# A change to a kernel

A Trainium2 kernel in raw Bass. Each change is traced through the code before it is run; then its result is given, and at the end why.

## The inputs

From the reference program:

~~~python
kernel_name = 'mk_hybrid_d1_jaxref_r8_91c56b'
~~~

The reference program's inputs, by name, type and shape:

~~~text
L0_attn_a_x: float32 [16, 256, 128]
L0_attn_a_W_attn: float32 [128, 384]
L0_attn_a_W_proj: float32 [128, 128]
L0_attn_b_W_in: float32 [128, 512]
L0_attn_b_conv_w: float32 [4, 1, 256]
L0_attn_b_conv_b: float32 [256]
L0_attn_b_W_x: float32 [256, 96]
L0_attn_b_W_dt: float32 [64, 256]
L0_attn_b_b_dt: float32 [256]
L0_attn_b_A_log: float32 [256, 16]
L0_attn_b_D: float32 [256]
L0_attn_b_W_out: float32 [256, 128]
L0_ffn_w_freq_real: float32 [128, 128]
L0_ffn_w_freq_imag: float32 [128, 128]
L0_ffn_bias: float32 [128]
~~~

## The kernel

This version passes the check below.

~~~python
from contextlib import ExitStack
import numpy as np
import concourse.bass as bass
from concourse import mybir
F32 = mybir.dt.float32
BF16 = mybir.dt.bfloat16
ALU = mybir.AluOpType
ACT = mybir.ActivationFunctionType
AX = mybir.AxisListType
P = 128
B, T, C = 16, 256, 128
TT = T // P
NH, HS, NL = 16, 8, 64
NP = NH // 2
POOLED = T // NL
NITER = 6
ZC = NL + HS
VC = HS + 1
DI, DT = 256, 2
NS, RK, KC = 16, 64, 4
NQ = 4
NU = DT * NS // NQ
EPS = 1e-5
LN_MOST = 2.0 ** 62
TAB = {}
_at = 0
for _name, _n in (("ident", P), ("halfones", P), ("cos", P), ("sin", P), ("nsin", P), ("icos", P),
                  ("insin", P), ("headmask", 4), ("part1", 1), ("part2", 1), ("eps", 1), ("one", 1)):
    TAB[_name] = (_at, _at + _n)
    _at += _n
TABW = _at
def shape_tables():
    tab = np.zeros((P, TABW), np.float32)
    p = np.arange(P)
    angle = 2 * np.pi * (np.outer(p, p) % C) / C
    def put(name, a):
        tab[:, TAB[name][0]:TAB[name][1]] = a
    put("ident", np.eye(P))
    put("halfones", (p[:, None] // NL == p[None, :] // NL))
    put("cos", np.cos(angle))
    put("sin", np.sin(angle))
    put("nsin", -np.sin(angle))
    put("icos", np.cos(angle) / C)
    put("insin", -np.sin(angle) / C)
    put("headmask", (p[:, None] // HS % 4 == np.arange(4)[None, :]) / POOLED)
    put("part1", -(p[:, None] // NS >= 1).astype(np.float32))
    put("part2", -(p[:, None] // NS >= 2).astype(np.float32))
    put("eps", EPS)
    put("one", 1.0)
    pick = np.zeros((3 * NS, NS, P), np.float32)
    for r in range(3 * NS):
        pick[r, r % NS, :] = 1.0
    return tab, pick.reshape(3 * NS, NS * P)
class Link:
    def __init__(self, sem, per_batch):
        self.sem, self.per_batch = sem, per_batch
    def start(self, b):
        self.base, self.n = b * self.per_batch, 0
    def __call__(self, eng, ins):
        self.n += 1
        ins.then_inc(self.sem, 1)
        eng.wait_ge(self.sem, self.base + self.n)
def hybrid_layer_kernel(nc, x, W_attn, W_proj, W_in, conv_w, conv_b, W_x, W_dt, b_dt, A_log, D, W_out,
                        w_re, w_im, bias, tab, pick, out):
    ctx = ExitStack()
    with ctx:
        def sb(name, shape, dt=F32):
            return ctx.enter_context(nc.sbuf_tensor(name, shape, dt))
        def sem(name):
            return ctx.enter_context(nc.semaphore(name))
        tb = sb("tb", [P, TABW])
        pick_f = sb("pick_f", [3 * NS, NS * P])
        pick_s = sb("pick_s", [3 * NS, NS, P], BF16)
        wqkv = sb("wqkv", [P, 3 * C])
        wproj = sb("wproj", [P, C])
        win = sb("win", [P, 2 * DI])
        convw_b = sb("convw_b", [P, KC, DI])
        wconv = sb("wconv", [P, KC, DI])
        convb = sb("convb", [P, DT])
        nconvb = sb("nconvb", [P, DT])
        wx = sb("wx", [P, DT, RK + 2 * NS])
        wx3 = sb("wx3", [P, DT, 2, 3, NS])
        wdt = sb("wdt", [RK, DI])
        bdt = sb("bdt", [P, DT])
        negA = sb("negA", [P, DT, NS])
        dskip = sb("dskip", [P, DT])
        wout = sb("wout", [P, DT, C])
        wre = sb("wre", [P, P])
        wim = sb("wim", [P, P])
        fT = sb("fT", [P, 2, P])
        ffnM = sb("ffnM", [P, P])
        bias_b = sb("bias_b", [P, C])
        def const(name):
            return tb[:, TAB[name][0]:TAB[name][1]]
        ident = const("ident")
        xin = sb("xin", [P, TT, C])
        a_st = sb("a_st", [P, TT, 6])
        pause = sb("pause", [P, 1])
        a_mv = sb("a_mv", [P, TT, 2])
        a_rs = sb("a_rs", [P, 4, TT])
        a_xn = sb("a_xn", [P, TT, C])
        a_xT = sb("a_xT", [P, T])
        qkT = sb("qkT", [P, 2, T])
        v1 = sb("v1", [P, TT, NH, VC])
        lm = sb("lm", [P, 2, NL])
        qz = sb("qz", [P, 4, NL])
        kz = sb("kz", [P, 4, NL])
        klu = sb("klu", [P, NL])
        nmaxL = sb("nmaxL", [P, TT * NH])
        EL = sb("EL", [P, 4, TT, 4 * NL])
        ELT = sb("ELT", [P, TT, NP, P])
        nmaxN = sb("nmaxN", [P, NP])
        EN = sb("EN", [P, NP, T])
        ENT = sb("ENT", [P, TT, NP, P])
        nmaxK = sb("nmaxK", [P, NP])
        Ks = sb("Ks", [P, NP, NL])
        sumK = sb("sumK", [P, NP])
        rsumK = sb("rsumK", [P, NP])
        den = sb("den", [P, NP])
        rden = sb("rden", [P, NP])
        Kbd = sb("Kbd", [P, NP, P])
        rsumN = sb("rsumN", [P, NP])
        wv = sb("wv", [P, NP, HS])
        Yz = sb("Yz", [P, NP, ZC])
        Hz = sb("Hz", [P, NP, ZC])
        Mr = sb("Mr", [P, NP, ZC])
        Ybd = sb("Ybd", [P, NP, P])
        Abd = sb("Abd", [P, NP, P])
        zp = sb("zp", [P, NP, 2 * VC])
        rsumL = sb("rsumL", [P, TT * NH])
        yat = sb("yat", [P, TT, NH, HS])
        yT = sb("yT", [P, T])
        x1 = sb("x1", [P, TT, C])
        x1b = sb("x1b", [P, TT, C])
        x2 = sb("x2", [P, TT, C])
        m_st = sb("m_st", [P, TT, 6])
        m_mv = sb("m_mv", [P, TT, 2])
        m_rs = sb("m_rs", [P, 4, TT])
        m_xn = sb("m_xn", [P, TT, C])
        xpT = sb("xpT", [P, KC - 1 + T])
        f_xT = sb("f_xT", [P, T])
        gate = sb("gate", [P, 2, DT, T])
        u = sb("u", [P, DT, T])
        sres = sb("sres", [P, DT, T])
        dlr = sb("dlr", [RK, T])
        bc = sb("bc", [3 * NS, 2, T])
        bch = sb("bch", [3 * NS, 2, T], BF16)
        bcs = sb("bcs", [3 * NS, 2, T], BF16)
        spa = sb("spa", [P, DT, T])
        spp = sb("spp", [P, DT, T])
        delta = sb("delta", [P, DT, T])
        du = sb("du", [P, DT, T])
        c_sb = sb("c_sb", [P, NS, T])
        dA = sb("dA", [P, 2, NQ, T])
        dBu = sb("dBu", [P, 2, NQ, T])
        hst = sb("hst", [P, 2, NQ, T])
        hc = sb("hc", [P, 2, NQ, T])
        ym = sb("ym", [P, DT, T])
        x3 = sb("x3", [P, TT, C])
        x3b = sb("x3b", [P, TT, C])
        x4 = sb("x4", [P, TT, C])
        PA = ctx.enter_context(nc.psum_tensor("PA", [P, 4, 512], F32))
        PM = ctx.enter_context(nc.psum_tensor("PM", [P, 4, 512], F32))
        names = """weights_in tables_in x_in x_out
            pick_cast convw_ready nconvb_ready wx3_ready negA_ready zeros_ready fT_ps fT_sb ffnM_ps ffnM_sb
            a_var a_rs0 a_xn_ready a_xT_ps a_xT_ready qk_ps qk_ready v_ps v_ready lm_ready
            K_ps K_sub K_exp K_ready L_ps L_sub L_exp LT_ps LT_act LT_dve
            N_ps N_max N_exp NT_ps NT_act NT_dve Kbd_ready cy_ps nv_ps Y_ready w_ready z0_ps z_ready
            Ybd_ready sq_ps A_bd M_ready cube_ps YZ_ready zp_ready
            y_ps y_ready yT_ps yT_ready proj_ps x1_ready x1b_ready
            f1_var f1_rs0 f1_xn_ready f1_xT_ps f1_xT_ready f1_ps x2_ready
            m_var m_rs0 m_xn_ready m_xT_ps m_xT_ready in_ps gate_exp gate_cut gate_ready u_ready
            dbl_ps dlr_ready bc_hi bc_ready dt_ps abs_read sp_ready delta_ready du_ready
            b_ps c_ps c_ready dA_ready dBu_ready h_ready hc_ready y_acc ym_ready out_ps x3_ready x3b_ready
            f2_var f2_rs0 f2_xn_ready f2_xT_ps f2_xT_ready f2_ps x4_ready
            dve_a dve_m act_a act_m filled expA""".split()
        S = {n: sem(n) for n in names}
        NW = 15
        dve_a, dve_m = Link(S["dve_a"], 19), Link(S["dve_m"], 14)
        act_a, act_m = Link(S["act_a"], 2), Link(S["act_m"], 4)
        block = ctx.enter_context(nc.Block())
        @block.sync
        def _(sp):
            def load_x(b):
                sp.dma_start(xin[:, :, :], x[bass.ds(b, 1), :, :].rearrange("b (t p) c -> p (b t) c", p=P)
                             ).then_inc(S["x_in"], 16)
            def store(b):
                sp.wait_ge(S["x4_ready"], b + 1)
                sp.dma_start(out[bass.ds(b, 1), :, :].rearrange("b (t p) c -> p (b t) c", p=P), x4[:, :, :]
                             ).then_inc(S["x_out"], 16)
            sp.dma_start(tb[:, :], tab).then_inc(S["tables_in"], 16)
            load_x(0)
            sp.dma_start(pick_f[:, :], pick).then_inc(S["weights_in"], 16)
            sp.dma_start(wqkv[:, :], W_attn).then_inc(S["weights_in"], 16)
            sp.dma_start(wproj[:, :], W_proj).then_inc(S["weights_in"], 16)
            sp.dma_start(wre[:, :], w_re).then_inc(S["weights_in"], 16)
            sp.dma_start(wim[:, :], w_im).then_inc(S["weights_in"], 16)
            sp.dma_start(win[:, :], W_in).then_inc(S["weights_in"], 16)
            sp.dma_start(convw_b[:, :, :], conv_w.rearrange("k a d -> a k d").broadcast_to([P, KC, DI])
                         ).then_inc(S["weights_in"], 16)
            sp.dma_start(convb[:, :], conv_b.rearrange("(t p) -> p t", p=P),
                         allow_slow_non_contiguous=True).then_inc(S["weights_in"], 16)
            sp.dma_start(wx[:, :, :], W_x.rearrange("(t p) r -> p t r", p=P)).then_inc(S["weights_in"], 16)
            sp.dma_start(wdt[:, :], W_dt).then_inc(S["weights_in"], 16)
            sp.dma_start(bdt[:, :], b_dt.rearrange("(t p) -> p t", p=P),
                         allow_slow_non_contiguous=True).then_inc(S["weights_in"], 16)
            sp.dma_start(negA[:, :, :], A_log.rearrange("(t p) n -> p t n", p=P)).then_inc(S["weights_in"], 16)
            sp.dma_start(dskip[:, :], D.rearrange("(t p) -> p t", p=P),
                         allow_slow_non_contiguous=True).then_inc(S["weights_in"], 16)
            sp.dma_start(wout[:, :, :], W_out.rearrange("(t p) c -> p t c", p=P)).then_inc(S["weights_in"], 16)
            sp.dma_start(bias_b[:, :], bias.rearrange("(a c) -> a c", a=1).broadcast_to([P, C])
                         ).then_inc(S["weights_in"], 16)
            with sp.Fori(1, B) as i:
                sp.wait_ge(S["x1_ready"], i)
                load_x(i)
                store(i - 1)
            store(B - 1)
            sp.wait_ge(S["x_out"], 16 * B)
        @block.tensor
        def _(pe):
            pe.wait_ge(S["tables_in"], 16)
            pe.wait_ge(S["weights_in"], 16 * NW)
            pe.matmul(PM[:, 0, 0:P], wre[:, :], const("cos"), start=True, stop=False)
            pe.matmul(PM[:, 0, 0:P], wim[:, :], const("sin"), start=False, stop=True)
            pe.matmul(PM[:, 0, P:2 * P], wim[:, :], const("cos"), start=True, stop=False)
            pe.matmul(PM[:, 0, P:2 * P], wre[:, :], const("nsin"), start=False, stop=True
                      ).then_inc(S["fT_ps"], 1)
            pe.wait_ge(S["fT_sb"], 1)
            pe.matmul(PM[:, 1, 0:P], fT[:, 0, :], const("icos"), start=True, stop=False)
            pe.matmul(PM[:, 1, 0:P], fT[:, 1, :], const("insin"), start=False, stop=True
                      ).then_inc(S["ffnM_ps"], 1)
            def turn(src, bank, done):
                for t in range(TT):
                    mm = pe.transpose(bank[:, t * P:(t + 1) * P], src[:, t, :], ident)
                mm.then_inc(done, 1)
            def front(b):
                pe.wait_ge(S["a_xn_ready"], b + 1)
                turn(a_xn, PA[:, 0, :], S["a_xT_ps"])
                pe.wait_ge(S["a_xT_ready"], b + 1)
                pe.matmul(PA[:, 1, 0:T], wqkv[:, 0:C], a_xT[:, :], start=True, stop=True)
                pe.matmul(PA[:, 1, T:2 * T], wqkv[:, C:2 * C], a_xT[:, :], start=True, stop=True
                          ).then_inc(S["qk_ps"], 1)
                for t in range(TT):
                    mm = pe.matmul(PA[:, 2, t * C:(t + 1) * C], a_xT[:, t * P:(t + 1) * P],
                                   wqkv[:, 2 * C:3 * C], start=True, stop=True)
                mm.then_inc(S["v_ps"], 1)
            def scores_L(b):
                pe.wait_ge(S["lm_ready"], b + 1)
                pe.wait_ge(S["v_ready"], b + 1)
                for t in range(TT):
                    for g in range(4):
                        mm = pe.matmul(PA[:, g, t * T:(t + 1) * T],
                                       qkT[32 * g:32 * g + 32, 0, t * P:(t + 1) * P],
                                       kz[32 * g:32 * g + 32, :, :], start=True, stop=True)
                mm.then_inc(S["L_ps"], 1)
            def scores_K(b):
                pe.wait_ge(S["LT_act"], b + 1)
                pe.wait_ge(S["LT_dve"], b + 1)
                for jp in range(2):
                    for g in range(4):
                        mm = pe.matmul(PA[:, g, jp * NL:(jp + 1) * NL],
                                       qz[32 * g:32 * g + 32, 2 * jp:2 * jp + 2, :],
                                       klu[32 * g:32 * g + 32, :], start=True, stop=True)
                mm.then_inc(S["K_ps"], 1)
            def scores_N(b):
                pe.wait_ge(S["K_sub"], b + 1)
                for jp in range(2):
                    for g in range(4):
                        mm = pe.matmul(PA[:, g, jp * T:(jp + 1) * T],
                                       qz[32 * g:32 * g + 32, 2 * jp:2 * jp + 2, :],
                                       qkT[32 * g:32 * g + 32, 1, :], start=True, stop=True)
                mm.then_inc(S["N_ps"], 1)
            def turn_L(b):
                pe.wait_ge(S["L_exp"], b + 1)
                for t in range(TT):
                    for p in range(NP):
                        mm = pe.transpose(PA[:, 2 * t + p // 4, p % 4 * P:(p % 4 + 1) * P],
                                          EL[:, p // 2, t, p % 2 * P:(p % 2 + 1) * P], ident)
                    mm.then_inc(S["LT_ps"], 1)
            def turn_N(b):
                pe.wait_ge(S["N_exp"], b + 1)
                for t in range(TT):
                    for p in range(NP):
                        mm = pe.transpose(PA[:, 2 * t + p // 4, p % 4 * P:(p % 4 + 1) * P],
                                          EN[:, p, t * P:(t + 1) * P], ident)
                    mm.then_inc(S["NT_ps"], 1)
            def inverse_start(b):
                pe.wait_ge(S["Kbd_ready"], b + 1)
                pe.wait_ge(S["NT_act"], b + 1)
                pe.matmul(PA[:, 0, :], const("halfones"), Ks[:, :, :], start=True, stop=True)
                for p in range(NP):
                    mm = pe.matmul(PA[:, 1, p * NL:(p + 1) * NL], Kbd[:, p, :], Ks[:, p, :],
                                   start=True, stop=True)
                mm.then_inc(S["cy_ps"], 1)
                pe.wait_ge(S["NT_dve"], b + 1)
                for p in range(NP):
                    for t in range(TT):
                        mm = pe.matmul(PA[:, 2, p * 2 * VC:(p + 1) * 2 * VC], ENT[:, t, p, :],
                                       v1[:, t, 2 * p:2 * p + 2, :], start=(t == 0), stop=(t == TT - 1))
                mm.then_inc(S["nv_ps"], 1)
                pe.wait_ge(S["w_ready"], b + 1)
                for p in range(NP):
                    mm = pe.matmul(PA[:, 3, p * HS:(p + 1) * HS], Kbd[:, p, :], wv[:, p, :],
                                   start=True, stop=True)
                mm.then_inc(S["z0_ps"], 1)
            def inverse_step(b, j):
                last = j == NITER - 1
                if j == 0:
                    pe.wait_ge(S["z_ready"], b + 1)
                for e in range(2):
                    pe.wait_ge(S["Ybd_ready"], b * 2 * NITER + 2 * j + e + 1)
                    for p in range(4):
                        q = 4 * e + p
                        mm = pe.matmul(PA[:, e, p * P:p * P + ZC], Ybd[:, q, :], Yz[:, q, :],
                                       start=True, stop=True)
                    mm.then_inc(S["sq_ps"], 1)
                for e in range(2):
                    pe.wait_ge(S["A_bd"], b * 2 * NITER + 2 * j + e + 1)
                    pe.wait_ge(S["M_ready"], b * 2 * NITER + 2 * j + e + 1)
                    c0 = NL if last else 0
                    for p in range(4):
                        q = 4 * e + p
                        mm = pe.matmul(PA[:, 2 + e, p * P + c0:p * P + ZC], Abd[:, q, :], Mr[:, q, c0:ZC],
                                       start=True, stop=True)
                    mm.then_inc(S["cube_ps"], 1)
            def attend(b):
                pe.wait_ge(S["zp_ready"], b + 1)
                for t in range(TT):
                    for p in range(NP):
                        at = (t * NP + p) * 2 * VC
                        mm = pe.matmul(PA[:, 0, at:at + 2 * VC], ELT[:, t, p, :], zp[:, p, :],
                                       start=True, stop=True)
                mm.then_inc(S["y_ps"], 1)
                pe.wait_ge(S["y_ready"], b + 1)
                turn(yat[:, :, :, :].rearrange("p t h d -> p t (h d)"), PA[:, 1, :], S["yT_ps"])
                pe.wait_ge(S["yT_ready"], b + 1)
                for t in range(TT):
                    mm = pe.matmul(PA[:, 2, t * C:(t + 1) * C], yT[:, t * P:(t + 1) * P], wproj[:, :],
                                   start=True, stop=True)
                mm.then_inc(S["proj_ps"], 1)
            def fourier(b, xn, bank_t, xT, bank_y, xn_ready, xT_ps, xT_ready, done):
                pe.wait_ge(xn_ready, b + 1)
                turn(xn, bank_t, xT_ps)
                pe.wait_ge(xT_ready, b + 1)
                for t in range(TT):
                    mm = pe.matmul(bank_y[:, t * C:(t + 1) * C], xT[:, t * P:(t + 1) * P], ffnM[:, :],
                                   start=True, stop=True)
                mm.then_inc(done, 1)
            def fourier1(b):
                fourier(b, a_xn, PA[:, 0, :], a_xT, PA[:, 1, :],
                        S["f1_xn_ready"], S["f1_xT_ps"], S["f1_xT_ready"], S["f1_ps"])
            def mamba_front(b):
                pe.wait_ge(S["m_xn_ready"], b + 1)
                turn(m_xn, PM[:, 0, :], S["m_xT_ps"])
                pe.wait_ge(S["m_xT_ready"], b + 1)
                for d in range(DT):
                    for k in range(KC):
                        pe.matmul(PM[:, 1, d * T:(d + 1) * T], wconv[:, k, d * P:(d + 1) * P],
                                  xpT[:, k:k + T], start=(k == 0), stop=(k == KC - 1))
                for d in range(DT):
                    mm = pe.matmul(PM[:, 2, d * T:(d + 1) * T], win[:, DI + d * P:DI + (d + 1) * P],
                                   xpT[:, KC - 1:KC - 1 + T], start=True, stop=True)
                mm.then_inc(S["in_ps"], 1)
                pe.wait_ge(S["u_ready"], b + 1)
                for d in range(DT):
                    pe.matmul(PM[0:RK, 0, 0:T], wx[:, d, 0:RK], u[:, d, :], start=(d == 0), stop=(d == DT - 1))
                for s in range(2):
                    for d in range(DT):
                        mm = pe.matmul(PM[0:3 * NS, 3, s * T:(s + 1) * T],
                                       wx3[:, d, s, :, :], u[:, d, :],
                                       start=(d == 0), stop=(d == DT - 1))
                mm.then_inc(S["dbl_ps"], 1)
                pe.wait_ge(S["dlr_ready"], b + 1)
                for d in range(DT):
                    mm = pe.matmul(PM[:, 1, d * T:(d + 1) * T], wdt[:, d * P:(d + 1) * P], dlr[:, :],
                                   start=True, stop=True)
                mm.then_inc(S["dt_ps"], 1)
                pe.wait_ge(S["bc_ready"], b + 1)
                pe.wait_ge(S["delta_ready"], b + 1)
            def spread_bc(b, q):
                if q > 0:
                    pe.wait_ge(S["dBu_ready"], b * NU + DT * q)
                for h in range(NQ // 2):
                    for n in range(2):
                        mm = pe.matmul(PM[:, h, n * T:(n + 1) * T], pick_s[:, NQ * q + 2 * h + n, :],
                                       bcs[:, 0, :], start=True, stop=True)
                mm.then_inc(S["b_ps"], 1)
                for h in range(NQ // 2):
                    if q > 0 or h > 0:
                        pe.wait_ge(S["c_ready"], b * NS // 2 + 2 * q + h)
                    for n in range(2):
                        mm = pe.matmul(PM[:, 2, n * T:(n + 1) * T], pick_s[:, NQ * q + 2 * h + n, :],
                                       bcs[:, 1, :], start=True, stop=True)
                    mm.then_inc(S["c_ps"], 1)
            def sum_states(b, k):
                d = k % DT
                pe.wait_ge(S["hc_ready"], b * NU + k + 1)
                for n in range(NQ):
                    mm = pe.matmul(PM[:, 3, d * T:(d + 1) * T], ident, hc[:, k % 2, n, :],
                                   start=(k == 0 and n == 0), stop=(k >= NU - DT and n == NQ - 1),
                                   skip_group_check=True)
                mm.then_inc(S["y_acc"], 1)
            def mamba_out(b):
                pe.wait_ge(S["ym_ready"], b + 1)
                for t in range(TT):
                    for d in range(DT):
                        mm = pe.matmul(PM[:, 0, t * C:(t + 1) * C], ym[:, d, t * P:(t + 1) * P],
                                       wout[:, d, :], start=(d == 0), stop=(d == DT - 1))
                mm.then_inc(S["out_ps"], 1)
                fourier(b, m_xn, PM[:, 1, :], f_xT, PM[:, 2, :],
                        S["f2_xn_ready"], S["f2_xT_ps"], S["f2_xT_ready"], S["f2_ps"])
            def attention(b, unit):
                front(b)
                scores_L(b)
                unit(0)
                turn_L(b)
                scores_K(b)
                scores_N(b)
                unit(1)
                turn_N(b)
                inverse_start(b)
                for j in range(NITER):
                    inverse_step(b, j)
                    unit(2 + j)
            def mamba_unit(b, k):
                if k % DT == 0:
                    spread_bc(b, k // DT)
                if k > 0:
                    sum_states(b, k - 1)
            pe.wait_ge(S["ffnM_sb"], 1)
            pe.wait_ge(S["pick_cast"], 1)
            pe.wait_ge(S["convw_ready"], 1)
            pe.wait_ge(S["wx3_ready"], 1)
            pe.wait_ge(S["zeros_ready"], 1)
            attention(0, lambda k: None)
            attend(0)
            fourier1(0)
            with pe.Fori(1, B) as i:
                mamba_front(i - 1)
                attention(i, lambda k: mamba_unit(i - 1, k))
                sum_states(i - 1, NU - 1)
                mamba_out(i - 1)
                attend(i)
                fourier1(i)
            mamba_front(B - 1)
            for k in range(NU):
                mamba_unit(B - 1, k)
            sum_states(B - 1, NU - 1)
            mamba_out(B - 1)
        @block.scalar
        def _(act):
            def copy(dst, src, scale=1.0):
                return act.activation(dst, src, ACT.Copy, scale=scale)
            def first_rstd(b, link, mv, rs, var, done):
                act.wait_ge(var, b + 1)
                link(act, act.activation(rs[:, 0, :], mv[:, :, 1], ACT.Ln, bias=const("eps")))
                act.activation(rs[:, 1, :], rs[:, 0, :], ACT.Exp, scale=-0.5).then_inc(done, 1)
            act.wait_ge(S["weights_in"], 16 * NW)
            act.wait_ge(S["tables_in"], 16)
            act.activation(negA[:, :, :], negA[:, :, :], ACT.Exp).then_inc(S["expA"], 1)
            act.wait_ge(S["expA"], 1)
            act.activation(negA[:, :, :], negA[:, :, :], ACT.Copy, scale=-1.0).then_inc(S["negA_ready"], 1)
            act.activation(pick_s[:, :, :], pick_f[:, :].rearrange("p (n m) -> p n m", m=P), ACT.Copy
                           ).then_inc(S["pick_cast"], 1)
            act.wait_ge(S["fT_ps"], 1)
            copy(fT[:, :, :], PM[:, 0, 0:2 * P].rearrange("p (a m) -> p a m", m=P)).then_inc(S["fT_sb"], 1)
            act.wait_ge(S["ffnM_ps"], 1)
            copy(ffnM[:, :], PM[:, 1, 0:P]).then_inc(S["ffnM_sb"], 1)
            act.wait_ge(S["negA_ready"], 1)
            act.wait_ge(S["nconvb_ready"], 1)
            act.wait_ge(S["zeros_ready"], 1)
            def front(b):
                act_a.start(b)
                first_rstd(b, act_a, a_mv, a_rs, S["a_var"], S["a_rs0"])
                act.wait_ge(S["a_xT_ps"], b + 1)
                copy(a_xT[:, :], PA[:, 0, 0:T]).then_inc(S["a_xT_ready"], 1)
                act.wait_ge(S["qk_ps"], b + 1)
                copy(qkT[:, :, :], PA[:, 1, :].rearrange("p (a t) -> p a t", a=2)).then_inc(S["qk_ready"], 1)
                act.wait_ge(S["L_sub"], b + 1)
                act.activation(EL[:, :, :, :], EL[:, :, :, :], ACT.Exp).then_inc(S["L_exp"], 1)
            def lifted_L(b):
                act.wait_ge(S["LT_ps"], b * TT + 1)
                copy(ELT[:, 0, :, :], PA[:, 0:2, :].rearrange("p a (q m) -> p (a q) m", m=P)
                     ).then_inc(S["LT_act"], 1)
                act.wait_ge(S["K_sub"], b + 1)
                act.activation(Ks[:, :, :], Ks[:, :, :], ACT.Exp).then_inc(S["K_exp"], 1)
                act.wait_ge(S["N_max"], b + 1)
                for p in range(NP):
                    ins = act.activation(EN[:, p, :], PA[:, p // 2, p % 2 * T:(p % 2 + 1) * T], ACT.Exp,
                                         bias=nmaxN[:, p:p + 1])
                ins.then_inc(S["N_exp"], 1)
            def inverse_start(b):
                act.wait_ge(S["NT_ps"], b * TT + 1)
                copy(ENT[:, 0, :, :], PA[:, 0:2, :].rearrange("p a (q m) -> p (a q) m", m=P)
                     ).then_inc(S["NT_act"], 1)
            def inverse_step(b, j):
                for e in range(2):
                    act.wait_ge(S["M_ready"], b * 2 * NITER + 2 * j + e + 1)
                    for s in range(2):
                        h = slice(s * NL, (s + 1) * NL)
                        ins = copy(Abd[h, 4 * e:4 * e + 4, s * NL:(s + 1) * NL],
                                   PA[h, e, :].rearrange("p (q m) -> p q m", m=P)[:, :, 0:NL], 0.25)
                    ins.then_inc(S["A_bd"], 1)
            def attend(b):
                act.wait_ge(S["yT_ps"], b + 1)
                copy(yT[:, :], PA[:, 1, 0:T]).then_inc(S["yT_ready"], 1)
                first_rstd(b, act_a, a_mv, a_rs, S["f1_var"], S["f1_rs0"])
                act.wait_ge(S["f1_xT_ps"], b + 1)
                copy(a_xT[:, :], PA[:, 0, 0:T]).then_inc(S["f1_xT_ready"], 1)
            def mamba_front(b):
                act_m.start(b)
                first_rstd(b, act_m, m_mv, m_rs, S["m_var"], S["m_rs0"])
                act.wait_ge(S["m_xT_ps"], b + 1)
                copy(xpT[:, KC - 1:KC - 1 + T], PM[:, 0, 0:T]).then_inc(S["m_xT_ready"], 1)
                act.wait_ge(S["in_ps"], b + 1)
                for d in range(DT):
                    act.activation(gate[:, 0, d, :], PM[:, 1, d * T:(d + 1) * T], ACT.Exp,
                                   scale=-1.0, bias=nconvb[:, d:d + 1])
                act.activation(gate[:, 1, :, :], PM[:, 2, :].rearrange("p (d t) -> p d t", t=T), ACT.Exp,
                               scale=-1.0).then_inc(S["gate_exp"], 1)
                act.wait_ge(S["gate_cut"], b + 1)
                link = act_m
                link(act, act.activation(gate[:, :, :, :], gate[:, :, :, :], ACT.Ln, bias=const("one")))
                act.activation(gate[:, :, :, :], gate[:, :, :, :], ACT.Exp, scale=-1.0
                               ).then_inc(S["gate_ready"], 1)
                act.wait_ge(S["dbl_ps"], b + 1)
                copy(dlr[:, :], PM[0:RK, 0, 0:T]).then_inc(S["dlr_ready"], 1)
                copy(bc[:, :, :], PM[0:3 * NS, 3, :].rearrange("p (s t) -> p s t", t=T))
                copy(bch[:, :, :], PM[0:3 * NS, 3, :].rearrange("p (s t) -> p s t", t=T)
                     ).then_inc(S["bc_hi"], 1)
                act.wait_ge(S["dt_ps"], b + 1)
                for d in range(DT):
                    ins = act.activation(spa[:, d, :], PM[:, 1, d * T:(d + 1) * T], ACT.Abs,
                                         bias=bdt[:, d:d + 1])
                ins.then_inc(S["abs_read"], 1)
                act.wait_ge(S["abs_read"], b + 1)
                link(act, act.activation(spa[:, :, :], spa[:, :, :], ACT.Exp, scale=-1.0))
                act.activation(spa[:, :, :], spa[:, :, :], ACT.Ln, bias=const("one")).then_inc(S["sp_ready"], 1)
                act.wait_ge(S["delta_ready"], b + 1)
            def mamba_unit(b, k):
                d, q = k % DT, k // DT
                if k >= 2:
                    act.wait_ge(S["h_ready"], b * NU + k - 1)
                for n in range(NQ):
                    ins = act.activation(dA[:, k % 2, n, 1:T], delta[:, d, 1:T], ACT.Exp,
                                         scale=negA[:, d, NQ * q + n:NQ * q + n + 1])
                ins.then_inc(S["dA_ready"], 1)
                if d == 0:
                    for h in range(NQ // 2):
                        act.wait_ge(S["c_ps"], b * NS // 2 + 2 * q + h + 1)
                        copy(c_sb[:, NQ * q + 2 * h:NQ * q + 2 * h + 2, :],
                             PM[:, 2, :].rearrange("p (n t) -> p n t", t=T)).then_inc(S["c_ready"], 1)
            def mamba_out(b):
                first_rstd(b, act_m, m_mv, m_rs, S["f2_var"], S["f2_rs0"])
                act.wait_ge(S["f2_xT_ps"], b + 1)
                copy(f_xT[:, :], PM[:, 1, 0:T]).then_inc(S["f2_xT_ready"], 1)
            def attention(b, unit):
                front(b)
                unit(0)
                lifted_L(b)
                unit(1)
                inverse_start(b)
                for j in range(NITER):
                    inverse_step(b, j)
                    unit(2 + j)
            attention(0, lambda k: None)
            attend(0)
            with act.Fori(1, B) as i:
                mamba_front(i - 1)
                attention(i, lambda k: mamba_unit(i - 1, k))
                mamba_out(i - 1)
                attend(i)
            mamba_front(B - 1)
            for k in range(NU):
                mamba_unit(B - 1, k)
            mamba_out(B - 1)
        @block.gpsimd
        def _(pool):
            pool.memset(Abd[:, :, :], 0.0)
            pool.memset(zp[:, :, :], 0.0)
            pool.memset(dA[:, :, :, :], 0.0)
            pool.memset(xpT[:, :], 0.0)
            pool.memset(v1[:, :, :, :], 1.0).then_inc(S["filled"], 1)
            pool.wait_ge(S["filled"], 1)
            pool.memset(zp[0:NL, :, HS], 1.0)
            pool.memset(zp[NL:P, :, VC + HS], 1.0).then_inc(S["zeros_ready"], 1)
            def block_diagonal(dst, src):
                n = src.shape[1]
                mask = const("halfones").rearrange("p (s m) -> p s m", m=NL)
                return pool.tensor_tensor(dst.rearrange("p q (s m) -> p q s m", m=NL),
                                          src[:, :, 0:NL].unsqueeze(2).broadcast_to([P, n, 2, NL]),
                                          mask.unsqueeze(1).broadcast_to([P, n, 2, NL]), ALU.mult)
            def inverse_start(b):
                pool.wait_ge(S["K_ready"], b + 1)
                block_diagonal(Kbd[:, :, :], Ks[:, :, :]).then_inc(S["Kbd_ready"], 1)
                pool.wait_ge(S["Y_ready"], b + 1)
                for e in range(2):
                    block_diagonal(Ybd[:, 4 * e:4 * e + 4, :], Yz[:, 4 * e:4 * e + 4, :]
                                   ).then_inc(S["Ybd_ready"], 1)
            def inverse_step(b, j):
                if j < NITER - 1:
                    for e in range(2):
                        pool.wait_ge(S["YZ_ready"], b * 2 * (NITER - 1) + 2 * j + e + 1)
                        block_diagonal(Ybd[:, 4 * e:4 * e + 4, :], Yz[:, 4 * e:4 * e + 4, :]
                                       ).then_inc(S["Ybd_ready"], 1)
            def biased(b, dst, src, ready, done):
                pool.wait_ge(ready, b + 1)
                pool.tensor_tensor(dst[:, :, :], src[:, :, :], bias_b[:, :].unsqueeze(1).broadcast_to([P, TT, C]),
                                   ALU.add).then_inc(done, 1)
            def mamba_front(b):
                pool.wait_ge(S["delta_ready"], b + 1)
                pool.tensor_tensor(du[:, :, :], delta[:, :, :], u[:, :, :], ALU.mult).then_inc(S["du_ready"], 1)
            def mamba_unit(b, k):
                d, q = k % DT, k // DT
                pool.wait_ge(S["h_ready"], b * NU + k + 1)
                pool.wait_ge(S["c_ready"], b * NS // 2 + 2 * q + 2)
                if k >= 2:
                    pool.wait_ge(S["y_acc"], b * NU + k - 1)
                pool.tensor_tensor(hc[:, k % 2, :, :], hst[:, k % 2, :, :], c_sb[:, NQ * q:NQ * (q + 1), :],
                                   ALU.mult).then_inc(S["hc_ready"], 1)
            def attention(b, unit):
                unit(0)
                unit(1)
                inverse_start(b)
                for j in range(NITER):
                    inverse_step(b, j)
                    unit(2 + j)
            pool.wait_ge(S["weights_in"], 16 * NW)
            pool.wait_ge(S["tables_in"], 16)
            attention(0, lambda k: None)
            biased(0, x1b, x1, S["x1_ready"], S["x1b_ready"])
            with pool.Fori(1, B) as i:
                mamba_front(i - 1)
                attention(i, lambda k: mamba_unit(i - 1, k))
                biased(i - 1, x3b, x3, S["x3_ready"], S["x3b_ready"])
                biased(i, x1b, x1, S["x1_ready"], S["x1b_ready"])
            mamba_front(B - 1)
            for k in range(NU):
                mamba_unit(B - 1, k)
            biased(B - 1, x3b, x3, S["x3_ready"], S["x3b_ready"])
        @block.vector
        def _(dve):
            dve.wait_ge(S["weights_in"], 16 * NW)
            dve.wait_ge(S["tables_in"], 16)
            dve.tensor_tensor(wconv[:, :, :], convw_b[:, :, :],
                              win[:, 0:DI].unsqueeze(1).broadcast_to([P, KC, DI]), ALU.mult
                              ).then_inc(S["convw_ready"], 1)
            for s in range(2):
                for r in range(3):
                    ins = dve.tensor_copy(wx3[:, :, s, r, :], wx[:, :, RK + s * NS:RK + (s + 1) * NS])
            ins.then_inc(S["wx3_ready"], 1)
            dve.tensor_scalar(nconvb[:, :], convb[:, :], -1.0, None, ALU.mult).then_inc(S["nconvb_ready"], 1)
            def statistics(b, link, src, st, mv, done):
                for t in range(TT):
                    ins = dve.bn_stats(st[:, t, :], src[:, t, :])
                link(dve, ins)
                dve.memset(pause[:, :], 0.0)
                for t in range(TT):
                    ins = dve.bn_aggr(mv[:, t, :], st[:, t, :])
                ins.then_inc(done, 1)
            def normalise(b, link, src, mv, rs, rs0, dst, done):
                dve.wait_ge(rs0, b + 1)
                link(dve, dve.tensor_tensor(rs[:, 2, :], rs[:, 1, :], rs[:, 1, :], ALU.mult))
                link(dve, dve.scalar_tensor_tensor(out=rs[:, 3, :], in0=mv[:, :, 1], scalar=EPS,
                                                   in1=rs[:, 2, :], op0=ALU.add, op1=ALU.mult))
                link(dve, dve.tensor_scalar(rs[:, 2, :], rs[:, 3, :], -0.5, 1.5, ALU.mult, ALU.add))
                link(dve, dve.tensor_tensor(rs[:, 3, :], rs[:, 2, :], rs[:, 1, :], ALU.mult))
                for t in range(TT):
                    ins = dve.tensor_scalar(dst[:, t, :], src[:, t, :], mv[:, t, 0:1], rs[:, 3, t:t + 1],
                                            ALU.subtract, ALU.mult)
                ins.then_inc(done, 1)
            def spread(ap, n):
                return ap.unsqueeze(2).broadcast_to([ap.shape[0], ap.shape[1], n])
            def front(b):
                dve_a.start(b)
                dve.wait_ge(S["x_in"], 16 * b + 16)
                statistics(b, dve_a, xin, a_st, a_mv, S["a_var"])
                normalise(b, dve_a, xin, a_mv, a_rs, S["a_rs0"], a_xn, S["a_xn_ready"])
                dve.wait_ge(S["v_ps"], b + 1)
                dve.tensor_copy(v1[:, :, :, 0:HS].rearrange("p t h d -> p (t h) d"),
                                PA[:, 2, 0:T].rearrange("p (t d) -> p t d", d=HS)
                                ).then_inc(S["v_ready"], 1)
                dve.wait_ge(S["qk_ready"], b + 1)
                dve_a(dve, dve.tensor_reduce(lm[:, :, :].rearrange("p a l -> p (a l)"),
                                             qkT[:, :, :].rearrange("p a (l r) -> p (a l) r", r=POOLED),
                                             AX.X, ALU.add))
                dve.tensor_tensor(qz[:, :, :], lm[:, 0, :].unsqueeze(1).broadcast_to([P, 4, NL]),
                                  spread(const("headmask"), NL), ALU.mult)
                dve.tensor_scalar(klu[:, :], lm[:, 1, :], 1.0 / POOLED, None, ALU.mult)
                dve.tensor_tensor(kz[:, :, :], lm[:, 1, :].unsqueeze(1).broadcast_to([P, 4, NL]),
                                  spread(const("headmask"), NL), ALU.mult).then_inc(S["lm_ready"], 1)
                dve.wait_ge(S["L_ps"], b + 1)
                flat = PA[:, :, :].rearrange("p a (j m) -> p (a j) m", m=NL)
                dve_a(dve, dve.tensor_reduce(nmaxL[:, :], flat, AX.X, ALU.max, negate=True))
                dve.tensor_tensor(EL[:, :, :, :].rearrange("p g t (j m) -> p (g t j) m", m=NL), flat,
                                  spread(nmaxL[:, :], NL), ALU.add).then_inc(S["L_sub"], 1)
            def softmax_K(b):
                dve.wait_ge(S["LT_ps"], b * TT + 2)
                dve.tensor_copy(ELT[:, 1, :, :], PA[:, 2:4, :].rearrange("p a (q m) -> p (a q) m", m=P)
                                ).then_inc(S["LT_dve"], 1)
                dve.wait_ge(S["K_ps"], b + 1)
                sc = PA[:, :, 0:2 * NL].rearrange("p g (j m) -> p g j m", m=NL)
                dve_a(dve, dve.tensor_reduce(nmaxK[:, :].rearrange("p (g j) -> p g j", j=2), sc,
                                             AX.X, ALU.max, negate=True))
                dve.tensor_tensor(Ks[:, :, :].rearrange("p (g j) m -> p g j m", j=2), sc,
                                  nmaxK[:, :].rearrange("p (g j) -> p g j", j=2).unsqueeze(3)
                                  .broadcast_to([P, 4, 2, NL]), ALU.add).then_inc(S["K_sub"], 1)
                dve.wait_ge(S["N_ps"], b + 1)
                dve.tensor_reduce(nmaxN[:, :], PA[:, :, :].rearrange("p g (j t) -> p (g j) t", t=T),
                                  AX.X, ALU.max, negate=True).then_inc(S["N_max"], 1)
                dve.wait_ge(S["K_exp"], b + 1)
                dve_a(dve, dve.tensor_reduce(sumK[:, :], Ks[:, :, :], AX.X, ALU.add))
                dve_a(dve, dve.reciprocal(rsumK[:, :], sumK[:, :]))
                dve.tensor_tensor(Ks[:, :, :], Ks[:, :, :], spread(rsumK[:, :], NL), ALU.mult
                                  ).then_inc(S["K_ready"], 1)
            def inverse_start(b):
                dve.wait_ge(S["NT_ps"], b * TT + 2)
                dve.tensor_copy(ENT[:, 1, :, :], PA[:, 2:4, :].rearrange("p a (q m) -> p (a q) m", m=P)
                                ).then_inc(S["NT_dve"], 1)
                dve.wait_ge(S["cy_ps"], b + 1)
                dve_a(dve, dve.tensor_reduce(den[:, :], PA[:, 0, :].rearrange("p (q m) -> p q m", m=NL),
                                             AX.X, ALU.max))
                dve_a(dve, dve.reciprocal(rden[:, :], den[:, :]))
                dve.tensor_tensor(Yz[:, :, 0:NL], PA[:, 1, :].rearrange("p (q m) -> p q m", m=NL),
                                  spread(rden[:, :], NL), ALU.mult).then_inc(S["Y_ready"], 1)
                dve.wait_ge(S["nv_ps"], b + 1)
                nv = PA[:, 2, 0:NP * 2 * VC].rearrange("p (q c) -> p q c", c=2 * VC)
                for s in range(2):
                    ins = dve.reciprocal(rsumN[s * NL:(s + 1) * NL, :], nv[s * NL:(s + 1) * NL, :, s * VC + HS])
                dve_a(dve, ins)
                for s in range(2):
                    ins = dve.tensor_tensor(wv[s * NL:(s + 1) * NL, :, :],
                                            nv[s * NL:(s + 1) * NL, :, s * VC:s * VC + HS],
                                            spread(rsumN[s * NL:(s + 1) * NL, :], HS), ALU.mult)
                ins.then_inc(S["w_ready"], 1)
                dve.wait_ge(S["z0_ps"], b + 1)
                dve.tensor_tensor(Yz[:, :, NL:ZC], PA[:, 3, 0:NP * HS].rearrange("p (q c) -> p q c", c=HS),
                                  spread(rden[:, :], HS), ALU.mult).then_inc(S["z_ready"], 1)
                dve.wait_ge(S["z_ready"], b + 1)
            def inverse_step(b, j):
                last = j == NITER - 1
                c0 = NL if last else 0
                for e in range(2):
                    dve.wait_ge(S["sq_ps"], b * 2 * NITER + 2 * j + e + 1)
                    q = slice(4 * e, 4 * e + 4)
                    au = PA[:, e, :].rearrange("p (q m) -> p q m", m=P)[:, :, c0:ZC]
                    dve.scalar_tensor_tensor(out=Hz[:, q, c0:ZC], in0=au, scalar=-15.0 / 13.0,
                                             in1=Yz[:, q, c0:ZC], op0=ALU.mult, op1=ALU.add)
                    dve.scalar_tensor_tensor(out=Mr[:, q, c0:ZC], in0=Yz[:, q, c0:ZC], scalar=-7.0,
                                             in1=au, op0=ALU.mult, op1=ALU.add
                                             ).then_inc(S["M_ready"], 1)
                for e in range(2):
                    dve.wait_ge(S["cube_ps"], b * 2 * NITER + 2 * j + e + 1)
                    q = slice(4 * e, 4 * e + 4)
                    cu = PA[:, 2 + e, :].rearrange("p (q m) -> p q m", m=P)
                    if last:
                        for s in range(2):
                            h = slice(s * NL, (s + 1) * NL)
                            ins = dve.scalar_tensor_tensor(out=zp[h, q, s * VC:s * VC + HS],
                                                           in0=Hz[h, q, NL:ZC], scalar=3.25,
                                                           in1=cu[h, :, NL:ZC], op0=ALU.mult, op1=ALU.subtract)
                        if e == 1:
                            ins.then_inc(S["zp_ready"], 1)
                    else:
                        dve.scalar_tensor_tensor(out=Yz[:, q, :], in0=Hz[:, q, :], scalar=3.25,
                                                 in1=cu[:, :, 0:ZC], op0=ALU.mult, op1=ALU.subtract
                                                 ).then_inc(S["YZ_ready"], 1)
            def attend(b):
                dve.wait_ge(S["y_ps"], b + 1)
                yp = PA[:, 0, 0:TT * NH * VC].rearrange("p (t c) -> p t c", c=VC)
                dve_a(dve, dve.reciprocal(rsumL[:, :], yp[:, :, HS]))
                dve.tensor_tensor(yat[:, :, :, :].rearrange("p t h d -> p (t h) d"), yp[:, :, 0:HS],
                                  spread(rsumL[:, :], HS), ALU.mult).then_inc(S["y_ready"], 1)
                dve.wait_ge(S["proj_ps"], b + 1)
                dve.tensor_tensor(x1[:, :, :], xin[:, :, :], PA[:, 2, 0:T].rearrange("p (t c) -> p t c", c=C),
                                  ALU.add).then_inc(S["x1_ready"], 1)
                dve.wait_ge(S["x1_ready"], b + 1)
                statistics(b, dve_a, x1, a_st, a_mv, S["f1_var"])
                normalise(b, dve_a, x1, a_mv, a_rs, S["f1_rs0"], a_xn, S["f1_xn_ready"])
                dve.wait_ge(S["f1_ps"], b + 1)
                dve.wait_ge(S["x1b_ready"], b + 1)
                dve.tensor_tensor(x2[:, :, :], x1b[:, :, :], PA[:, 1, 0:T].rearrange("p (t c) -> p t c", c=C),
                                  ALU.add).then_inc(S["x2_ready"], 1)
            def mamba_front(b):
                dve_m.start(b)
                dve.wait_ge(S["x2_ready"], b + 1)
                statistics(b, dve_m, x2, m_st, m_mv, S["m_var"])
                normalise(b, dve_m, x2, m_mv, m_rs, S["m_rs0"], m_xn, S["m_xn_ready"])
                dve.wait_ge(S["gate_exp"], b + 1)
                dve.tensor_scalar(gate[:, :, :, :], gate[:, :, :, :], LN_MOST, None, ALU.min
                                  ).then_inc(S["gate_cut"], 1)
                dve.wait_ge(S["gate_ready"], b + 1)
                for d in range(DT):
                    ins = dve.scalar_tensor_tensor(out=u[:, d, :], in0=PM[:, 1, d * T:(d + 1) * T],
                                                   scalar=convb[:, d:d + 1], in1=gate[:, 0, d, :],
                                                   op0=ALU.add, op1=ALU.mult)
                ins.then_inc(S["u_ready"], 1)
                dve.tensor_tensor(sres[:, :, :], PM[:, 2, :].rearrange("p (d t) -> p d t", t=T),
                                  gate[:, 1, :, :], ALU.mult)
                dve.wait_ge(S["bc_hi"], b + 1)
                dve_m(dve, dve.scalar_tensor_tensor(out=bc[:, :, :], in0=bch[:, :, :],
                                                    scalar=const("part1")[0:3 * NS, :], in1=bc[:, :, :],
                                                    op0=ALU.mult, op1=ALU.add))
                dve_m(dve, dve.tensor_copy(bch[:, :, :], bc[:, :, :]))
                dve.scalar_tensor_tensor(out=bcs[:, :, :], in0=bch[:, :, :],
                                         scalar=const("part2")[0:3 * NS, :], in1=bc[:, :, :],
                                         op0=ALU.mult, op1=ALU.add).then_inc(S["bc_ready"], 1)
                dve.wait_ge(S["abs_read"], b + 1)
                for d in range(DT):
                    ins = dve.tensor_scalar(spp[:, d, :], PM[:, 1, d * T:(d + 1) * T], bdt[:, d:d + 1], 0.0,
                                            ALU.add, ALU.max)
                dve_m(dve, ins)
                dve.wait_ge(S["sp_ready"], b + 1)
                dve.tensor_tensor(delta[:, :, :], spp[:, :, :], spa[:, :, :], ALU.add
                                  ).then_inc(S["delta_ready"], 1)
                dve.wait_ge(S["du_ready"], b + 1)
            def mamba_unit(b, k):
                d, q = k % DT, k // DT
                if d == 0:
                    dve.wait_ge(S["b_ps"], b * NS // NQ + q + 1)
                if k >= 2:
                    dve.wait_ge(S["h_ready"], b * NU + k - 1)
                dve.tensor_tensor(dBu[:, k % 2, :, :], PM[:, 0:2, :].rearrange("p a (n t) -> p (a n) t", t=T),
                                  du[:, d, :].unsqueeze(1).broadcast_to([P, NQ, T]), ALU.mult
                                  ).then_inc(S["dBu_ready"], 1)
                dve.wait_ge(S["dBu_ready"], b * NU + k + 1)
                dve.wait_ge(S["dA_ready"], b * NU + k + 1)
                if k >= 2:
                    dve.wait_ge(S["hc_ready"], b * NU + k - 1)
                dve.tensor_tensor_scan(hst[:, k % 2, :, :].rearrange("p n t -> p (n t)"),
                                       dA[:, k % 2, :, :].rearrange("p n t -> p (n t)"),
                                       dBu[:, k % 2, :, :].rearrange("p n t -> p (n t)"),
                                       0.0, ALU.mult, ALU.add).then_inc(S["h_ready"], 1)
            def mamba_out(b):
                dve.wait_ge(S["y_acc"], b * NU + NU)
                for d in range(DT):
                    ins = dve.scalar_tensor_tensor(out=ym[:, d, :], in0=u[:, d, :], scalar=dskip[:, d:d + 1],
                                                   in1=PM[:, 3, d * T:(d + 1) * T], op0=ALU.mult, op1=ALU.add)
                dve_m(dve, ins)
                dve.tensor_tensor(ym[:, :, :], ym[:, :, :], sres[:, :, :], ALU.mult).then_inc(S["ym_ready"], 1)
                dve.wait_ge(S["out_ps"], b + 1)
                dve.tensor_tensor(x3[:, :, :], x2[:, :, :], PM[:, 0, 0:T].rearrange("p (t c) -> p t c", c=C),
                                  ALU.add).then_inc(S["x3_ready"], 1)
                dve.wait_ge(S["x3_ready"], b + 1)
                statistics(b, dve_m, x3, m_st, m_mv, S["f2_var"])
                normalise(b, dve_m, x3, m_mv, m_rs, S["f2_rs0"], m_xn, S["f2_xn_ready"])
                dve.wait_ge(S["f2_ps"], b + 1)
                dve.wait_ge(S["x3b_ready"], b + 1)
                if not isinstance(b, int) or b > 0:
                    dve.wait_ge(S["x_out"], 16 * b)
                dve.tensor_tensor(x4[:, :, :], x3b[:, :, :], PM[:, 2, 0:T].rearrange("p (t c) -> p t c", c=C),
                                  ALU.add).then_inc(S["x4_ready"], 1)
            def attention(b, unit):
                front(b)
                unit(0)
                softmax_K(b)
                unit(1)
                inverse_start(b)
                for j in range(NITER):
                    inverse_step(b, j)
                    unit(2 + j)
            dve.wait_ge(S["zeros_ready"], 1)
            attention(0, lambda k: None)
            attend(0)
            with dve.Fori(1, B) as i:
                mamba_front(i - 1)
                attention(i, lambda k: mamba_unit(i - 1, k))
                mamba_out(i - 1)
                attend(i)
            mamba_front(B - 1)
            for k in range(NU):
                mamba_unit(B - 1, k)
            mamba_out(B - 1)
            print("links", dve_a.n, dve_m.n, act_a.n, act_m.n)
_INS = ['L0_attn_a_x', 'L0_attn_a_W_attn', 'L0_attn_a_W_proj', 'L0_attn_b_W_in', 'L0_attn_b_conv_w',
        'L0_attn_b_conv_b', 'L0_attn_b_W_x', 'L0_attn_b_W_dt', 'L0_attn_b_b_dt', 'L0_attn_b_A_log',
        'L0_attn_b_D', 'L0_attn_b_W_out', 'L0_ffn_w_freq_real', 'L0_ffn_w_freq_imag', 'L0_ffn_bias']
def kernel(**inputs):
    import numpy as _np
    import concourse.bacc as _bacc
    from concourse import mybir as _mybir
    from concourse.bass_utils import run_bass_kernel_spmd as _run
    nc = _bacc.Bacc("TRN2", target_bir_lowering=False, num_devices=1)
    tab, pick = shape_tables()
    arrays, args = {}, []
    for name, a in [(n, inputs[n]) for n in _INS] + [("tab", tab), ("pick", pick)]:
        a = _np.ascontiguousarray(a)
        arrays[f"in_{name}"] = a
        args.append(nc.dram_tensor(f"in_{name}", a.shape, _mybir.dt.from_np(a.dtype), kind="ExternalInput").ap())
    args.append(nc.dram_tensor("out_x", (B, T, C), F32, kind="ExternalOutput").ap())
    hybrid_layer_kernel(nc, *args)
    r = _run(nc, [arrays], core_ids=[0])
    return r.results[0]["out_x"]
~~~

## The check

Each version is built for the chip and then run in the instruction-level simulator with its race detector on. The run must end, and the outputs must be finite and agree with the reference within bounds. A version can fail by a data race, a semaphore race, a deadlock, NaN or inf, wrong values, a read of memory that it has not written, or a refusal by the build. The simulator fills memory that was never written with NaN and refuses most reads of bytes that still belong to an earlier tile.

## Change 1, to the kernel above

~~~diff
--- before.py
+++ after.py
@@ -210,7 +210,11 @@
             sp.dma_start(wout[:, :, :], W_out.rearrange("(t p) c -> p t c", p=P)).then_inc(S["weights_in"], 16)
             sp.dma_start(bias_b[:, :], bias.rearrange("(a c) -> a c", a=1).broadcast_to([P, C])
                          ).then_inc(S["weights_in"], 16)
-            with sp.Fori(1, B) as i:
+            sp.wait_ge(S["x1_ready"], 1)
+            load_x(1)
+            store(0)
+            with sp.Fori(2, B) as i:
+                sp.wait_ge(S["x_out"], 16 * (i - 1))
                 sp.wait_ge(S["x1_ready"], i)
                 load_x(i)
                 store(i - 1)
@@ -846,7 +850,7 @@
                 normalise(b, dve_m, x3, m_mv, m_rs, S["f2_rs0"], m_xn, S["f2_xn_ready"])
                 dve.wait_ge(S["f2_ps"], b + 1)
                 dve.wait_ge(S["x3b_ready"], b + 1)
-                if not isinstance(b, int) or b > 0:
+                if isinstance(b, int):
                     dve.wait_ge(S["x_out"], 16 * b)
                 dve.tensor_tensor(x4[:, :, :], x3b[:, :, :], PM[:, 2, 0:T].rearrange("p (t c) -> p t c", c=C),
                                   ALU.add).then_inc(S["x4_ready"], 1)
@@ -871,7 +875,6 @@
             for k in range(NU):
                 mamba_unit(B - 1, k)
             mamba_out(B - 1)
-            print("links", dve_a.n, dve_m.n, act_a.n, act_m.n)
 _INS = ['L0_attn_a_x', 'L0_attn_a_W_attn', 'L0_attn_a_W_proj', 'L0_attn_b_W_in', 'L0_attn_b_conv_w',
         'L0_attn_b_conv_b', 'L0_attn_b_W_x', 'L0_attn_b_W_dt', 'L0_attn_b_b_dt', 'L0_attn_b_A_log',
         'L0_attn_b_D', 'L0_attn_b_W_out', 'L0_ffn_w_freq_real', 'L0_ffn_w_freq_imag', 'L0_ffn_bias']
~~~

### Trace

1. The hunks in order.
 - Sync queue: the loop `sp.Fori(1, B)` becomes a peeled trip (wait `x1_ready` 1, `load_x(1)`, `store(0)`) plus `sp.Fori(2, B)`, with a new `sp.wait_ge(S["x_out"], 16 * (i - 1))` at the head. Touches `xin`, `x4`, semaphores `x_in`, `x_out`, `x1_ready`, `x4_ready`.
 - Vector `mamba_out`: the wait `x_out >= 16*b` is now emitted only when `b` is a Python int. Touches `x4`.
 - The `print` at the end of the vector block goes.

2. Sync queue by hand, B = 16. Peeled: `x1_ready >= 1`, load batch 1, `x4_ready >= 1`, store 0. Loop i = 2: `x_out >= 16` (store 0 landed), `x1_ready >= 2`, load 2, `x4_ready >= 2`, store 1. i = 8: `x_out >= 112` (stores 0..6), `x1_ready >= 8`, load 8, `x4_ready >= 8`, store 7. i = 15: `x_out >= 224` (stores 0..13), load 15, store 14. After: `store(15)` waits `x4_ready >= 16`, then `x_out >= 256`. All 16 loads and stores are issued once. `load_x(1)` uses `bass.ds(1, 1)`, as `load_x(0)` already uses `bass.ds(0, 1)`; `store(0)` has the form of `store(B - 1)`. Coverage closes.

3. Vector by hand. In the Fori the calls are `mamba_out(i - 1)`, with `i - 1` a register expression, so `isinstance(b, int)` is false and no wait is emitted for batches 0..14. For `mamba_out(15)` the wait `x_out >= 240` stays. Question: what keeps the write of `x4` for batch b, b = 1..14, behind the store of batch b-1, which reads `x4`?

4. Search for an indirect chain, b = 1. The vector engine writes `x4` for batch 1 in loop trip i = 2. Before it in that trip comes `attention(2, ...)`, whose `front(2)` begins `dve.wait_ge(S["x_in"], 16 * b + 16)`, that is `x_in >= 48`. That value needs loads 0, 1, 2 all complete. Load 2 is issued by the sync queue only after `sp.wait_ge(S["x_out"], 16)`, so after store 0 has fully landed. Then `x4` for batch 1 is written after store 0. The chain: store 0 completes, `x_out` 16, sync passes, load 2 issued, `x_in` 48, vector passes, `x4` written. Each link is a semaphore wait, and no FIFO completion is assumed.

5. General trip i: the write of `x4` for batch i-1 needs store i-2. `front(i)` waits `x_in >= 16*i + 16`, met only with load i; load i follows `x_out >= 16*(i-1)`, stores 0..i-2. Trip 8: `x_in >= 144`, load 8, `x_out >= 112`, stores 0..6; batch 7 is written, needing store 6. Trip 15: `x_out >= 224`, stores 0..13; batch 14 is written. Trip 1: batch 0, no earlier store. Batch 15 has its own direct wait for 240. Closed by `sp.wait_ge(S["x_out"], 16 * (i - 1))`.

6. Could two DMAs in flight fill `x_in` or `x_out` early? The Trainium skill's DMA page warns that sharing a semaphore between in-flight DMAs lets a later one's partial increments meet an earlier threshold. At `x_out >= 16*(i-1)` the sync queue has issued exactly i-1 stores, so the full count means all landed. On `x_in`, load i is issued after `x1_ready >= i`, and x1 of batch i-1 follows vector's wait for load i-1. So only one load is in flight; no early fill. Vector's last wait of 240: store 15 is issued only after `x4_ready >= 16`, which follows that wait, so 15 stores are the most issued by then. Closed.

7. Deadlock? Sync at trip i waits for store i-2, already issued; DMA engines do not wait on semaphores. Load i needs `x1_ready >= i`, from `attend(i-1)` in vector trip i-1, which comes after `mamba_out(i-2)`; that raises `x4_ready` to i-1, the value `store(i-2)` waits for. Sync thus reaches trip i without a cycle. Vector trip i waits for load i, needing only earlier work. `store(i-1)` then waits `x4_ready >= i`, raised in vector trip i. No loop.

8. `xin` reuse: load i overwrites after `x1_ready >= i`, when the vector engine has read batch i-1 in `x1 = xin + PA`; statistics and normalisation of that batch precede the chain to proj. The peeled trip carries `sp.wait_ge(S["x1_ready"], 1)` likewise. For the written value of `x4`, `store(b)` still waits `x4_ready >= b + 1`.

9. The `print` emits no instruction. Link counts (19, 14) depend on calls to the links; the removed wait is not one of them, so bases hold.

10. Forecast: a pass. The riskiest access is the vector write of `x4` without a direct wait, closed by `x_in >= 16*i + 16` standing behind the sync queue's new `x_out` wait. The residual risk is a detector that would not carry order through a DMA issued behind a wait.

Verdict before the run: it passes the check (chance of passing: 92 in 100).

### Result

The version passed the check.

## Why change 1 passed

A near version failed with a data race:

~~~text
RaceCondition: Single-core race (core 0)
WRITE(x4) without proper synchronization with prior op READ(x4) that updates x_out to 240, but this WRITE only waited on x_out >= 224. The prior op is SDMA packets on HWDGE queue of SP (qSPDynamicHW) engines 0,1,2,3,4,5,6,7,8,9,10,11,12,13,14,15 (#46 on engine 0).
Prior Instruction I-94 :  SP DMACopy out=[dt.float32@out_x_set:R[SP_tmp_92][[128, 128], [16384, 2], [1, 128]], R64[SP_bcreg1_lo:SP_bcreg1_hi]] in=[dt.float32@x4_set:[[256, 128], [128, 2], [1, 128]], R64[SP_bcreg1_lo:SP_bcreg1_hi]] queue=qSPDynamicHW mode=Copy oob_is_err=True cce_op=AluOpType.bypass single_packet=False ant_dge_precooked=True  update:S[x_out]+=16
[cut]
~~~

From that version to this one:

~~~diff
--- before.py
+++ after.py
@@ -851,4 +851,6 @@
                 dve.wait_ge(S["f2_ps"], b + 1)
                 dve.wait_ge(S["x3b_ready"], b + 1)
+                if isinstance(b, int):
+                    dve.wait_ge(S["x_out"], 16 * b)
                 dve.tensor_tensor(x4[:, :, :], x3b[:, :, :], PM[:, 2, 0:T].rearrange("p (t c) -> p t c", c=C),
                                   ALU.add).then_inc(S["x4_ready"], 1)
~~~

The easiest place to break is the vector engine's reuse of `x4` for batch b while store b-1 may still read it. Inside the loop the direct wait is gone: `b` is `i - 1`, not an int.

Order comes instead through the input. The sync queue runs `sp.wait_ge(S["x_out"], 16 * (i - 1))` before `load_x(i)`. The vector `front(i)` waits for `x_in >= 16*i + 16`, which only load i can complete. So the write of batch i-1 follows stores 0..i-2.

No load follows load 15, so this chain ends at `x_out >= 224`, stores 0..13. Batch 15 must also wait for store 14, which brings `x_out` to 240. The line that gives this is `if isinstance(b, int):` with `dve.wait_ge(S["x_out"], 16 * b)`, 240 for `mamba_out(B - 1)`.

The near version lacks those two lines. Its message names this pair: the store's READ of `x4` "updates x_out to 240", and the WRITE "only waited on x_out >= 224". The 224 is what load 15 passed on.

The rule comes from the code and the message, and the skill's DMA page agrees: the completion semaphore's full count, not a partial one, shows that a DMA is done.

On a chip. No chip run of this version is shown, and a pass in the simulator leaves that open.

The trace in hindsight. The forecast was right. Steps 4 and 5 decided it: the chain from `x_out` through load i and `x_in` to the write of `x4`, with batch 15 on "its own direct wait for 240". Recounted: trip 8 gives 144 and 112, trip 15 gives 224, the last wait 240; all agree. 

The result settles the doubt in step 10: the detector does carry order through a DMA issued behind a wait. The near version's message shows it too, since its 224 can reach the vector engine only through load 15. Step 6's ruling on early fills stands on the code and the skill's DMA page.

To carry over. When a direct buffer-reuse wait is replaced by a chain through a later load, run the last iteration by hand: where no further load follows, the final write must still be ordered behind the store before it, here by its own wait.
